# A change to a kernel

A Trainium2 kernel in Tile for eight cores. Each change is traced through the code before it is run; then its result is given, and at the end why.

## The inputs

From the reference program:

~~~python
kernel_name = 'mk_flamingo_gated_d1_seqx_r2_763abb'
~~~

The reference program's inputs, by name, type and shape, before any split over the cores:

~~~text
x: bfloat16 [16, 256, 2048]
ctx_1024: bfloat16 [16, 256, 512]
g_xattn: bfloat16 [1]
g_ffn: bfloat16 [1]
L0_xattn_Wq: bfloat16 [256, 256]
L0_xattn_Wk: bfloat16 [256, 256]
L0_xattn_Wv: bfloat16 [256, 256]
L0_xattn_Wskip: bfloat16 [256, 256]
L0_ffn_lora_A: bfloat16 [8, 16, 2048]
L0_ffn_lora_B: bfloat16 [8, 2048, 16]
L0_ffn_W: bfloat16 [2048, 2048]
L0_ffn_bias: bfloat16 [2048]
L0_ffn_lora_weights: bfloat16 [8]
~~~

## The kernel

This version passes the check below.

~~~python
import concourse.bass as bass
import concourse.tile as tile
from concourse import mybir
from concourse.libnrt import PhysicalAddress, get_dma_mask_from_physical, logical_to_physical_core_id
ALL = ("core_a", "core_b", "hbm")
BF = mybir.dt.bfloat16
F32 = mybir.dt.float32
ACT = mybir.ActivationFunctionType
ALU = mybir.AluOpType
AX = mybir.AxisListType
def input_shard_spec():
    return {
        "x": (ALL, None, None),
        "ctx_1024": (ALL, None, None),
        "L0_ffn_W": (ALL, None),
        "L0_ffn_lora_B": (None, ALL, None),
    }
def _phys(logical, node):
    return logical_to_physical_core_id(logical, node & 1, trn_type="TRN2")
def kernel(tc, ins, outs):
    nc = tc.nc
    out = outs[0]
    x, ctx = ins["x"], ins["ctx_1024"]
    P, N, M, C = 128, 2048, 512, 256
    NT, NCH = N // P, 4
    GROUPS = [list(range(8))]
    LO, HI = 2.0 ** -100, 2.0 ** 100
    QUARTERS = tuple((512 * k, 512) for k in range(4))
    PIECES = {(0, 0): QUARTERS, (0, 1): QUARTERS, (1, 0): QUARTERS,
              (1, 1): QUARTERS[:1] + tuple((256 * k, 256) for k in range(2, 8))}
    OWN = {k: {1: ((0, 1024),), 3: ((1024, 1024),)} for k in ((0, 0), (0, 1), (1, 0))}
    OWN[1, 1] = {2: ((0, 1024),), 5: ((1024, 768),), 6: ((1024 + 768, 256),)}
    from contextlib import ExitStack
    with ExitStack() as st:
        cst = st.enter_context(tc.sbuf_pool(name="cst", bufs=1))
        wrk = st.enter_context(tc.sbuf_pool(name="wrk", bufs=2))
        ps = st.enter_context(tc.psum_pool(name="ps", bufs=2))
        early = tc.sbuf_pool(name="early", bufs=1)
        ear = early.__enter__()
        xs = [[cst.tile([P, N], BF, name=f"xs{b}{t}") for t in range(2)] for b in range(2)]
        cx = [cst.tile([P, 2, M], BF, name=f"cx{b}") for b in range(2)]
        wq = ear.tile([P, 4, 2, C], BF, name="wq")
        small = cst.tile([P, 2], BF, name="small")
        Wsh = ear.tile([P, 2, N], BF, name="Wsh")
        la = ear.tile([P, N], BF, name="la")
        lb = ear.tile([P, 2, 8, 16], BF, name="lb")
        lw = ear.tile([8, 1], BF, name="lw")
        bb = cst.tile([P, N], BF, name="bb")
        def wload(eng, i, k):
            eng.dma_start(out=wq[:, i], in_=ins["L0_xattn_" + k][:, :].rearrange("(t p) c -> p t c", p=P))
        nc.gpsimd.dma_start(out=small[:, 0:1], in_=ins["g_xattn"][:].partition_broadcast(P))
        nc.gpsimd.dma_start(out=small[:, 1:2], in_=ins["g_ffn"][:].partition_broadcast(P))
        nc.gpsimd.dma_start(out=lw[:], in_=ins["L0_ffn_lora_weights"][:].rearrange("(n a) -> n a", a=1))
        for k in range(2):
            sl = slice(k * 1024, (k + 1) * 1024)
            nc.sync.dma_start(out=xs[0][0][:, sl], in_=x[0, 0:P, sl])
            nc.scalar.dma_start(out=xs[0][1][:, sl], in_=x[0, P:2 * P, sl])
        wload(nc.sync, 0, "Wq")
        wload(nc.scalar, 1, "Wk")
        nc.scalar.dma_start(out=cx[0][:], in_=ctx[0, :, :].rearrange("(t p) m -> p t m", p=P))
        wload(nc.sync, 2, "Wv")
        wload(nc.sync, 3, "Wskip")
        nc.sync.dma_start(out=Wsh[:], in_=ins["L0_ffn_W"][:, :].rearrange("(t p) n -> p t n", p=P))
        nc.sync.dma_start(out=la[:], in_=ins["L0_ffn_lora_A"][:, :, :].rearrange("n r d -> (n r) d"))
        for t in range(2):
            nc.sync.dma_start(out=lb[:, t], in_=ins["L0_ffn_lora_B"][:, t * P:(t + 1) * P, :].rearrange("n p r -> p n r"))
        nc.sync.dma_start(out=xs[1][0][:], in_=x[1, 0:P, :])
        nc.sync.dma_start(out=cx[1][:], in_=ctx[1, :, :].rearrange("(t p) m -> p t m", p=P))
        nc.sync.dma_start(out=xs[1][1][:], in_=x[1, P:2 * P, :])
        nc.sync.dma_start(out=bb[:], in_=ins["L0_ffn_bias"][:].partition_broadcast(P))
        identf = cst.tile([P, P], F32, name="identf")
        nc.gpsimd.memset(identf[:], 1.0)
        nc.gpsimd.affine_select(out=identf[:], in_=identf[:], compare_op=ALU.is_equal, fill=0.0, base=0,
                                pattern=[[-1, P]], channel_multiplier=1)
        ident = cst.tile([P, P], BF, name="ident")
        nc.gpsimd.tensor_copy(ident[:], identf[:])
        eye2 = cst.tile([P, 2, C], BF, name="eye2")
        nc.gpsimd.memset(eye2[:], 0.0)
        for t in range(2):
            nc.gpsimd.tensor_copy(eye2[:, t, t * P:(t + 1) * P], identf[:])
        nhalf = cst.tile([P, 2], F32, name="nhalf")
        nc.gpsimd.memset(nhalf[:], -0.5)
        onesc = cst.tile([P, 1], BF, name="onesc")
        nc.gpsimd.memset(onesc[:], 1.0)
        VT = [cst.tile([P, 4, C + 2], BF, name=f"VT{b}") for b in range(2)]
        for b in range(2):
            nc.gpsimd.memset(VT[b][:, :, C:C + 2], 1.0)
        th = cst.tile([P, 2], F32, name="th")
        nc.scalar.activation(th[:], nhalf[:], ACT.Exp)
        nc.scalar.activation(th[:], small[:, 0:2], ACT.Tanh)
        tx, tf = th[:, 0:1], th[:, 1:2]
        sel = ear.tile([8, P], BF, name="sel")
        nc.gpsimd.memset(sel[:], 2.0)
        nc.gpsimd.affine_select(out=sel[:], in_=sel[:], compare_op=ALU.is_ge, fill=0.0, base=0,
                                pattern=[[1, P]], channel_multiplier=-16)
        nc.gpsimd.affine_select(out=sel[:], in_=sel[:], compare_op=ALU.is_ge, fill=0.0, base=15,
                                pattern=[[-1, P]], channel_multiplier=16)
        zeros = ear.tile([P, 512], BF, name="zeros")
        nc.vector.memset(zeros[:], 0.0)
        def warm_up():
            pz = ps.tile([P, 512], F32, name="pz", tag="sk")
            for _ in range(12):
                nc.tensor.matmul(pz[:], zeros[:, 0:P], zeros[:], start=True, stop=True)
        AT = cst.tile([P, 2, C], BF, name="AT")
        wvT = cst.tile([P, 2, C], BF, name="wvT")
        wsT = cst.tile([P, 2, C], F32, name="wsT")
        def prep_keys_weight():
            pa = ps.tile([P, 2, 512], F32, name="pa", tag="e")
            for h in range(2):
                for t in range(2):
                    nc.tensor.matmul(pa[:, h, 0:C], wq[:, 1, t, h * P:(h + 1) * P], wq[:, 0, t, :], start=(t == 0), stop=(t == 1))
            nc.scalar.activation(AT[:], pa[:, :, 0:C], ACT.Copy, scale=1.0 / 16.0)
        def prep_weight(i, dst):
            pv = ps.tile([P, 2, C], BF, name="pv", tag="sk")
            for h in range(2):
                for t in range(2):
                    nc.tensor.transpose(pv[:, h, t * P:(t + 1) * P], wq[:, i, t, h * P:(h + 1) * P], ident[:])
            nc.scalar.activation(dst[:], pv[:], ACT.Identity, scale=tx)
        st1 = cst.tile([P, 4, 4, 6], F32, name="st1")
        mv = cst.tile([P, 4, 2], F32, name="mv")
        rr = cst.tile([P, 4], F32, name="rr")
        S = [cst.tile([P, 2, C], BF, name=f"S{b}") for b in range(2)]
        Kr = [cst.tile([P, 2, M], BF, name=f"Kr{b}") for b in range(2)]
        def prep_values(b):
            pv = ps.tile([P, 4, C], F32, name="pvv", tag="e")
            for mt in range(4):
                for h in range(2):
                    nc.tensor.matmul(pv[:, mt, :], cx[b][:, h, mt * P:(mt + 1) * P], wvT[:, h, :], start=(h == 0), stop=(h == 1))
            nc.scalar.copy(VT[b][:, :, 0:C], pv[:])
        def bn(b, t, k):
            nc.vector.bn_stats(st1[:, b * 2 + t, k, :], xs[b][t][:, k * 512:(k + 1) * 512])
        def rstd(b, t):
            i = b * 2 + t
            nc.vector.bn_aggr(mv[:, i, :], st1[:, i, :, :].rearrange("p a b -> p (a b)"))
            nc.vector.tensor_scalar(rr[:, i:i + 1], mv[:, i, 1:2], 1e-5, None, ALU.add)
            nc.gpsimd.tensor_tensor(rr[:, i:i + 1], rr[:, i:i + 1], nhalf[:, 0:1], ALU.pow)
        def centre(b, t):
            i = b * 2 + t
            nc.vector.tensor_scalar(xs[b][t][:], xs[b][t][:], mv[:, i, 0:1], None, ALU.subtract)
        def stats(b, t):
            for k in range(4):
                bn(b, t, k)
            rstd(b, t)
            centre(b, t)
        def prep_keys(b, t):
            i = b * 2 + t
            pk = ps.tile([P, M], F32, name="pk", tag="acc")
            for h in range(2):
                nc.tensor.matmul(pk[:], AT[:, h, t * P:(t + 1) * P], cx[b][:, h, :], start=(h == 0), stop=(h == 1))
            nc.scalar.activation(Kr[b][:, t, :], pk[:], ACT.Identity, scale=rr[:, i:i + 1])
        def prep_skip(b, t):
            i = b * 2 + t
            nc.vector.scalar_tensor_tensor(S[b][:, t, :], wsT[:, t, :], rr[:, i:i + 1], eye2[:, t, :], ALU.mult, ALU.add)
        Wt = cst.tile([P, 8, NT * C], BF, name="Wt")
        Wl = ear.tile([P, NT, C], BF, name="Wl")
        bT = ear.tile([P, C], BF, name="bT")
        sums = ear.tile([P, 3], F32, name="sums")
        nmean = ear.tile([P, 3], F32, name="nmean")
        junk = ear.tile([P, N], BF, name="junk")
        def ffn_sums():
            for t in range(2):
                nc.vector.tensor_scalar(junk[:], Wsh[:, t, :], 1.0, 0.0, ALU.mult, ALU.add, accum_out=sums[:, t:t + 1])
            nc.vector.tensor_scalar(junk[:], la[:], 1.0, 0.0, ALU.mult, ALU.add, accum_out=sums[:, 2:3])
            nc.vector.tensor_scalar(nmean[:], sums[:], 1.0 / N, None, ALU.mult)
        def ffn_centre():
            for t in range(2):
                nc.vector.tensor_scalar(Wsh[:, t, :], Wsh[:, t, :], nmean[:, t:t + 1], None, ALU.subtract)
            return nc.vector.tensor_scalar(la[:], la[:], nmean[:, 2:3], None, ALU.subtract).ins
        def ffn_lora():
            pb = ps.tile([P, C], BF, name="pb", tag="acc")
            for t in range(2):
                nc.tensor.transpose(pb[:, t * P:(t + 1) * P], lb[:, t].rearrange("p n r -> p (n r)"), ident[:])
            pq = ps.tile([P, 1], F32, name="pq", tag="sk")
            nc.tensor.matmul(pq[:], sel[:], lw[:], start=True, stop=True)
            coef = ear.tile([P, 1], F32, name="coef")
            nc.vector.tensor_copy(coef[:], pq[:])
            nc.vector.tensor_scalar(bT[:], pb[:], coef[:], None, ALU.mult)
        def prep_ffn(k0, k1):
            for k in range(k0, k1, 4):
                pw = ps.tile([P, 4, C], F32, name="pw", tag="e")
                for j in range(4):
                    sl = slice((k + j) * P, (k + j + 1) * P)
                    nc.tensor.matmul(pw[:, j, :], la[:, sl], bT[:], start=True, stop=False)
                    for t in range(2):
                        nc.tensor.matmul(pw[:, j, t * P:(t + 1) * P], Wsh[:, t, sl], ident[:], start=False, stop=(t == 1))
                nc.scalar.copy(Wl[:, k:k + 2, :], pw[:, 0:2, :])
                nc.vector.tensor_copy(Wl[:, k + 2:k + 4, :], pw[:, 2:4, :])
        def bias_rows():
            nc.vector.tensor_scalar(bb[:], bb[:], tf, None, ALU.mult)
        x1T = [cst.tile([P, NT, C], BF, name=f"x1T{b}") for b in range(2)]
        cnt = cst.tile([P, 2], F32, name="cnt")
        cntb = cst.tile([P, 2], BF, name="cntb")
        tot = cst.tile([1, 1], F32, name="tot")
        good = cst.tile([1, 1], mybir.dt.int32, name="good")
        RI = [cst.tile([P, NT], F32, name=f"RI{b}") for b in range(2)]
        def scores(b, ch):
            PT = wrk.tile([P, 4, 512], BF, name="PT")
            for m2 in range(2):
                e = ps.tile([P, 2, 512], F32, name="e", tag="e")
                for j in range(2):
                    for h in range(2):
                        nc.tensor.matmul(e[:, j, :], Kr[b][:, h, (2 * m2 + j) * P:(2 * m2 + j + 1) * P],
                                         xs[b][h][:, ch * 512:(ch + 1) * 512], start=(h == 0), stop=(h == 1))
                nc.scalar.activation(PT[:, 2 * m2:2 * m2 + 2, :], e[:], ACT.Exp)
            return PT
        def values(b, ch, PT):
            for j0 in (0, 2):
                sk = ps.tile([P, 2, C], F32, name="sk", tag="sk")
                for j in range(2):
                    sl = slice((ch * 4 + j0 + j) * P, (ch * 4 + j0 + j + 1) * P)
                    for h in range(2):
                        nc.tensor.matmul(sk[:, j, :], xs[b][h][:, sl], S[b][:, h, :], start=(h == 0), stop=(h == 1))
                for j in range(2):
                    nt = ch * 4 + j0 + j
                    acc = ps.tile([P, C + 1], F32, name="acc", tag="acc")
                    for mt in range(4):
                        nc.tensor.matmul(acc[:], PT[:, mt, (j0 + j) * P:(j0 + j + 1) * P], VT[b][:, mt, 0:C + 1],
                                         start=(mt == 0), stop=(mt == 3))
                    nc.vector.reciprocal(RI[b][:, nt:nt + 1], acc[:, C:C + 1])
                    tmp = wrk.tile([P, C], F32, name="tmp")
                    nc.scalar.activation(tmp[:], acc[:, 0:C], ACT.Identity, scale=RI[b][:, nt:nt + 1])
                    nc.vector.tensor_tensor(x1T[b][:, nt, :], sk[:, j, :], tmp[:], ALU.add)
        def flag(b):
            a = wrk.tile([P, NT], F32, name="fa")
            nc.vector.tensor_scalar(a[:], RI[b][:], LO, None, ALU.is_ge)
            nc.vector.scalar_tensor_tensor(a[:], RI[b][:], HI, a[:], ALU.is_le, ALU.mult, accum_out=cnt[:, b:b + 1])
        def flags():
            pc = ps.tile([1, 2], F32, name="pc", tag="e")
            nc.tensor.matmul(pc[:], onesc[:], cntb[:], start=True, stop=True)
            two = wrk.tile([1, 2], F32, name="two")
            nc.vector.tensor_scalar(two[:], pc[:], 1.0, 0.0, ALU.mult, ALU.add, accum_out=tot[:])
            nc.vector.tensor_copy(good[:], tot[:])
        def exact_attention(b):
            for nt in range(NT):
                sl = slice(nt * P, (nt + 1) * P)
                pe = ps.tile([P, M], F32, name="pe", tag="e")
                for h in range(2):
                    nc.tensor.matmul(pe[:], xs[b][h][:, sl], Kr[b][:, h, :], start=(h == 0), stop=(h == 1))
                nm = wrk.tile([P, 1], F32, name="nm")
                nc.vector.tensor_reduce(nm[:], pe[:], op=ALU.max, axis=AX.X, negate=True)
                p = wrk.tile([P, M], BF, name="p")
                rs = wrk.tile([P, 1], F32, name="rs")
                nc.scalar.activation(p[:], pe[:], ACT.Exp, bias=nm[:], accum_out=rs[:])
                ri = wrk.tile([P, 1], F32, name="ri")
                nc.vector.reciprocal(ri[:], rs[:])
                nc.vector.tensor_scalar(p[:], p[:], ri[:], None, ALU.mult)
                pt = ps.tile([P, 4, P], BF, name="pt", tag="acc")
                for mt in range(4):
                    nc.tensor.transpose(pt[:, mt, :], p[:, mt * P:(mt + 1) * P], ident[:])
                pts = wrk.tile([P, 4, P], BF, name="pts")
                nc.vector.tensor_copy(pts[:], pt[:])
                ac = ps.tile([P, C], F32, name="ac", tag="sk")
                for h in range(2):
                    nc.tensor.matmul(ac[:], xs[b][h][:, sl], S[b][:, h, :], start=(h == 0), stop=False)
                for mt in range(4):
                    nc.tensor.matmul(ac[:], pts[:, mt, :], VT[b][:, mt, 0:C], start=False, stop=(mt == 3))
                nc.scalar.copy(x1T[b][:, nt, :], ac[:])
        st2 = cst.tile([P, 4, 4, 6], F32, name="st2")
        mv2 = cst.tile([P, 4, 2], F32, name="mv2")
        s2 = cst.tile([P, 4], F32, name="s2")
        def ln2(b, t):
            i = b * 2 + t
            for k in range(4):
                pr = ps.tile([P, 512], BF, name="pr", tag="acc")
                for j in range(4):
                    nc.tensor.transpose(pr[:, j * P:(j + 1) * P], x1T[b][:, k * 4 + j, t * P:(t + 1) * P], ident[:])
                nc.vector.bn_stats(st2[:, i, k, :], pr[:])
                nc.vector.scalar_tensor_tensor(xs[b][t][:, k * 512:(k + 1) * 512], pr[:], mv[:, i, 0:1],
                                               bb[:, k * 512:(k + 1) * 512], ALU.add, ALU.add)
            nc.vector.bn_aggr(mv2[:, i, :], st2[:, i, :, :].rearrange("p a b -> p (a b)"))
            nc.vector.tensor_scalar(s2[:, i:i + 1], mv2[:, i, 1:2], 1e-5, None, ALU.add)
            if b:
                nc.scalar.activation(s2[:, i:i + 1], s2[:, i:i + 1], ACT.Sqrt)
                nc.vector.reciprocal(s2[:, i:i + 1], s2[:, i:i + 1])
            else:
                nc.gpsimd.tensor_tensor(s2[:, i:i + 1], s2[:, i:i + 1], nhalf[:, 0:1], ALU.pow)
            nc.vector.tensor_tensor(s2[:, i:i + 1], s2[:, i:i + 1], tf, ALU.mult)
        obs = {}
        def ffn_mm(b, t, c0, n, pf=None):
            if pf is None:
                pf = ps.tile([P, n], F32, name="pf", tag="sk")
            oc = c0 // 512
            for kt in range(NT):
                rhs = (Wt[:, 2 * oc:2 * oc + 2, kt * C:(kt + 1) * C] if n == 512 else
                       Wt[:, c0 // C, kt * C + c0 % C:kt * C + c0 % C + n])
                nc.tensor.matmul(pf[:], x1T[b][:, kt, t * P:(t + 1) * P], rhs, start=(kt == 0), stop=(kt == NT - 1))
            return pf
        def ffn_out(b, t, c0, n, pf):
            i = b * 2 + t
            if (b, t, c0 // 1024) not in obs:
                obs[b, t, c0 // 1024] = cst.tile([P, 1024], BF, name=f"ob{t}{c0 // 1024}", tag=f"ob{t}{c0 // 1024}")
            nc.vector.scalar_tensor_tensor(obs[b, t, c0 // 1024][:, c0 % 1024:c0 % 1024 + n], pf[:], s2[:, i:i + 1],
                                           xs[b][t][:, c0:c0 + n], ALU.mult, ALU.add)
        def ffn(b, t, oc, parts=(512,)):
            c0 = oc * 512
            for n in parts:
                ffn_out(b, t, c0, n, ffn_mm(b, t, c0, n))
                c0 += n
        def gather(b, t, land):
            def piece(c0, n):
                return obs[b, t, c0 // 1024][:, c0 % 1024:c0 % 1024 + n]
            rows = out[:, :, :].rearrange("(q b) c n -> b c q n", b=2)[b, t * P:(t + 1) * P]
            pieces = PIECES[b, t]
            with tc.collective(replica_groups=GROUPS, shared_outs=[land[:]], sems=len(pieces), stream=f"g{b}{t}") as cc:
                for arm in tc.SwitchCoreId([mybir.EngineType.Pool, mybir.EngineType.SP], n=256):
                    r = arm.logical % 8
                    l0 = arm.logical - r
                    if r:
                        tgt = PhysicalAddress.from_phys(_phys(l0, arm.node_id_4))
                        mask = get_dma_mask_from_physical(arm.pa.phys, tgt.phys)
                        for i, (c0, n) in enumerate(pieces):
                            cc.remote_dma(land[:, r - 1, c0:c0 + n], piece(c0, n), remote_sem=cc.sems[i],
                                          pid=tgt.pnc, routing_id=tgt.rid, dma_engine_mask=mask)
                    else:
                        cc.wait_entry_barrier(synchronizes=[land[:]])
                        inc = sum(bin(get_dma_mask_from_physical(_phys(l0 + q, arm.node_id_4), arm.pa.phys)).count("1")
                                  for q in range(1, 8))
                        for i, (c0, n) in enumerate(pieces):
                            for c1, m in OWN[b, t].get(i, ()):
                                nc.sync.dma_start(out=rows[:, 0, c1:c1 + m], in_=piece(c1, m))
                            cc.wait_inc(cc.sems[i], inc, acquire=[land[:, :, c0:c0 + n]])
                            nc.sync.dma_start(out=rows[:, 1:8, c0:c0 + n], in_=land[:, :, c0:c0 + n])
        PT = [[None] * NCH for _ in range(2)]
        ET = mybir.EngineType
        with tc.manual_schedule(engines={ET.PE, ET.Activation, ET.DVE}):
            warm_up()
            prep_keys_weight()
            prep_weight(2, wvT)
            for k in (0, 1):
                for t in range(2):
                    bn(0, t, 2 * k)
                    bn(0, t, 2 * k + 1)
                    if k:
                        rstd(0, t)
            centre(0, 0)
            centre(0, 1)
            prep_keys(0, 0)
            prep_keys(0, 1)
            prep_values(0)
            prep_weight(3, wsT)
            prep_skip(0, 0)
            prep_skip(0, 1)
            PT[0][0] = scores(0, 0)
            ffn_sums()
            PT[0][1] = scores(0, 1)
            values(0, 0, PT[0][0])
            ffn_lora()
            centred = ffn_centre()
            PT[0][2] = scores(0, 2)
            prep_ffn(0, 16)
        values(0, 1, PT[0][1])
        with tc.collective(replica_groups=GROUPS, shared_outs=[Wt[:]], sems=1) as cc:
            inc = cc.remote_dma_broadcast_einops(Wt[:], Wl[:].rearrange("p k c -> p (k c)"), remote_sem=cc.sems[0],
                                                 repeat="R p f -> S p R f")
            cc.wait_inc(cc.sems[0], inc, acquire=[Wt[:]])
        with tc.issue_after(centred):
            stats(1, 0)
        PT[0][3] = scores(0, 3)
        values(0, 2, PT[0][2])
        with tc.issue_after(centred):
            stats(1, 1)
        for t in range(2):
            prep_keys(1, t)
            prep_skip(1, t)
        prep_values(1)
        PT[1][0] = scores(1, 0)
        values(0, 3, PT[0][3])
        flag(0)
        with tc.issue_after(centred):
            bias_rows()
        early.__exit__(None, None, None)
        lpool = st.enter_context(tc.sbuf_pool(name="lpool", bufs=1))
        land = [lpool.tile([P, 7, N], BF, name=f"land{t}") for t in range(2)]
        for ch in range(NCH):
            if ch + 1 < NCH:
                PT[1][ch + 1] = scores(1, ch + 1)
            values(1, ch, PT[1][ch])
        flag(1)
        nc.vector.tensor_copy(cntb[:], cnt[:])
        ln2(0, 0)
        ffn(0, 0, 0)
        flags()
        ffn(0, 0, 1, parts=(256, 256))
        v = nc.values_load(good[0:1, 0:1], min_val=0, max_val=2 * N)
        with tc.If(v < 2 * N):
            nc.sync.dma_start(out=xs[0][0][:], in_=x[0, 0:P, :])
            centre(0, 0)
            for b in range(2):
                exact_attention(b)
            ln2(0, 0)
            ffn(0, 0, 0)
            ffn(0, 0, 1)
        ffn(0, 0, 2)
        ln2(0, 1)
        ffn(0, 0, 3)
        ln2(1, 0)
        gather(0, 0, land[0])
        for oc in range(4):
            ffn(0, 1, oc)
            if oc == 1:
                ln2(1, 1)
        gather(0, 1, land[1])
        for oc in range(4):
            ffn(1, 0, oc)
        gather(1, 0, land[0])
        for oc in range(4):
            ffn(1, 1, oc, parts=(512,) if oc == 0 else (256, 256))
        gather(1, 1, land[1])
~~~

## The check

Each version is built for the chip and then run in the instruction-level simulator with its race detector on. The run must end, and the outputs must be finite and agree with the reference within bounds. A version can fail by a data race, a semaphore race, a deadlock, NaN or inf, wrong values, a read of memory that it has not written, or a refusal by the build. The simulator fills memory that was never written with NaN and refuses most reads of bytes that still belong to an earlier tile. Tile gives a tile its slot at its first write; tiles of one tag take their slots in the order in which the code first writes them, while other ready work may be reordered; a deadlock over slots is found when the kernel is built.

## Change 1, to the kernel above

~~~diff
--- before.py
+++ after.py
@@ -25,20 +25,18 @@
     NT, NCH = N // P, 4
     GROUPS = [list(range(8))]
     LO, HI = 2.0 ** -100, 2.0 ** 100
-    QUARTERS = tuple((512 * k, 512) for k in range(4))
-    PIECES = {(0, 0): QUARTERS, (0, 1): QUARTERS, (1, 0): QUARTERS,
-              (1, 1): QUARTERS[:1] + tuple((256 * k, 256) for k in range(2, 8))}
-    OWN = {k: {1: ((0, 1024),), 3: ((1024, 1024),)} for k in ((0, 0), (0, 1), (1, 0))}
-    OWN[1, 1] = {2: ((0, 1024),), 5: ((1024, 768),), 6: ((1024 + 768, 256),)}
     from contextlib import ExitStack
     with ExitStack() as st:
         cst = st.enter_context(tc.sbuf_pool(name="cst", bufs=1))
-        wrk = st.enter_context(tc.sbuf_pool(name="wrk", bufs=2))
         ps = st.enter_context(tc.psum_pool(name="ps", bufs=2))
-        early = tc.sbuf_pool(name="early", bufs=1)
+        midp, wrkp = tc.sbuf_pool(name="mid", bufs=1), tc.sbuf_pool(name="wrk", bufs=2)
+        mid, wrk = midp.__enter__(), wrkp.__enter__()
+        early = tc.sbuf_pool(name="early", bufs=1, side="right")
         ear = early.__enter__()
+        psep = tc.psum_pool(name="pse", bufs=2)
+        pse = psep.__enter__()
         xs = [[cst.tile([P, N], BF, name=f"xs{b}{t}") for t in range(2)] for b in range(2)]
-        cx = [cst.tile([P, 2, M], BF, name=f"cx{b}") for b in range(2)]
+        cx = [mid.tile([P, 2, M], BF, name=f"cx{b}") for b in range(2)]
         wq = ear.tile([P, 4, 2, C], BF, name="wq")
         small = cst.tile([P, 2], BF, name="small")
         Wsh = ear.tile([P, 2, N], BF, name="Wsh")
@@ -68,13 +66,13 @@
         nc.sync.dma_start(out=cx[1][:], in_=ctx[1, :, :].rearrange("(t p) m -> p t m", p=P))
         nc.sync.dma_start(out=xs[1][1][:], in_=x[1, P:2 * P, :])
         nc.sync.dma_start(out=bb[:], in_=ins["L0_ffn_bias"][:].partition_broadcast(P))
-        identf = cst.tile([P, P], F32, name="identf")
+        identf = mid.tile([P, P], F32, name="identf")
         nc.gpsimd.memset(identf[:], 1.0)
         nc.gpsimd.affine_select(out=identf[:], in_=identf[:], compare_op=ALU.is_equal, fill=0.0, base=0,
                                 pattern=[[-1, P]], channel_multiplier=1)
         ident = cst.tile([P, P], BF, name="ident")
         nc.gpsimd.tensor_copy(ident[:], identf[:])
-        eye2 = cst.tile([P, 2, C], BF, name="eye2")
+        eye2 = mid.tile([P, 2, C], BF, name="eye2")
         nc.gpsimd.memset(eye2[:], 0.0)
         for t in range(2):
             nc.gpsimd.tensor_copy(eye2[:, t, t * P:(t + 1) * P], identf[:])
@@ -82,7 +80,7 @@
         nc.gpsimd.memset(nhalf[:], -0.5)
         onesc = cst.tile([P, 1], BF, name="onesc")
         nc.gpsimd.memset(onesc[:], 1.0)
-        VT = [cst.tile([P, 4, C + 2], BF, name=f"VT{b}") for b in range(2)]
+        VT = [mid.tile([P, 4, C + 2], BF, name=f"VT{b}") for b in range(2)]
         for b in range(2):
             nc.gpsimd.memset(VT[b][:, :, C:C + 2], 1.0)
         th = cst.tile([P, 2], F32, name="th")
@@ -101,11 +99,11 @@
             pz = ps.tile([P, 512], F32, name="pz", tag="sk")
             for _ in range(12):
                 nc.tensor.matmul(pz[:], zeros[:, 0:P], zeros[:], start=True, stop=True)
-        AT = cst.tile([P, 2, C], BF, name="AT")
-        wvT = cst.tile([P, 2, C], BF, name="wvT")
-        wsT = cst.tile([P, 2, C], F32, name="wsT")
+        AT = mid.tile([P, 2, C], BF, name="AT")
+        wvT = mid.tile([P, 2, C], BF, name="wvT")
+        wsT = mid.tile([P, 2, C], F32, name="wsT")
         def prep_keys_weight():
-            pa = ps.tile([P, 2, 512], F32, name="pa", tag="e")
+            pa = pse.tile([P, 2, 512], F32, name="pa", tag="e")
             for h in range(2):
                 for t in range(2):
                     nc.tensor.matmul(pa[:, h, 0:C], wq[:, 1, t, h * P:(h + 1) * P], wq[:, 0, t, :], start=(t == 0), stop=(t == 1))
@@ -119,10 +117,10 @@
         st1 = cst.tile([P, 4, 4, 6], F32, name="st1")
         mv = cst.tile([P, 4, 2], F32, name="mv")
         rr = cst.tile([P, 4], F32, name="rr")
-        S = [cst.tile([P, 2, C], BF, name=f"S{b}") for b in range(2)]
-        Kr = [cst.tile([P, 2, M], BF, name=f"Kr{b}") for b in range(2)]
+        S = [mid.tile([P, 2, C], BF, name=f"S{b}") for b in range(2)]
+        Kr = [mid.tile([P, 2, M], BF, name=f"Kr{b}") for b in range(2)]
         def prep_values(b):
-            pv = ps.tile([P, 4, C], F32, name="pvv", tag="e")
+            pv = pse.tile([P, 4, C], F32, name="pvv", tag="e")
             for mt in range(4):
                 for h in range(2):
                     nc.tensor.matmul(pv[:, mt, :], cx[b][:, h, mt * P:(mt + 1) * P], wvT[:, h, :], start=(h == 0), stop=(h == 1))
@@ -151,8 +149,8 @@
         def prep_skip(b, t):
             i = b * 2 + t
             nc.vector.scalar_tensor_tensor(S[b][:, t, :], wsT[:, t, :], rr[:, i:i + 1], eye2[:, t, :], ALU.mult, ALU.add)
-        Wt = cst.tile([P, 8, NT * C], BF, name="Wt")
-        Wl = ear.tile([P, NT, C], BF, name="Wl")
+        Wl = mid.tile([P, 7, 8, P], BF, name="Wl")
+        WtA = cst.tile([P, 8, 4 * 1024], BF, name="WtA")
         bT = ear.tile([P, C], BF, name="bT")
         sums = ear.tile([P, 3], F32, name="sums")
         nmean = ear.tile([P, 3], F32, name="nmean")
@@ -177,14 +175,22 @@
             nc.vector.tensor_scalar(bT[:], pb[:], coef[:], None, ALU.mult)
         def prep_ffn(k0, k1):
             for k in range(k0, k1, 4):
-                pw = ps.tile([P, 4, C], F32, name="pw", tag="e")
+                pw = pse.tile([P, 4, C], F32, name="pw", tag="e")
                 for j in range(4):
                     sl = slice((k + j) * P, (k + j + 1) * P)
                     nc.tensor.matmul(pw[:, j, :], la[:, sl], bT[:], start=True, stop=False)
                     for t in range(2):
                         nc.tensor.matmul(pw[:, j, t * P:(t + 1) * P], Wsh[:, t, sl], ident[:], start=False, stop=(t == 1))
-                nc.scalar.copy(Wl[:, k:k + 2, :], pw[:, 0:2, :])
-                nc.vector.tensor_copy(Wl[:, k + 2:k + 4, :], pw[:, 2:4, :])
+                for eng, a in ((nc.scalar.copy, 0), (nc.vector.tensor_copy, 2)):
+                    kk = k % 8 + a
+                    dst = Wl[:, 0:6:5, kk:kk + 2, :] if k < 8 else Wl[:, 2:4, kk:kk + 2, :]
+                    eng(dst.rearrange("p h k o -> p k h o"), pw[:, a:a + 2, :].rearrange("p k (h o) -> p k h o", h=2))
+                if k == 4:
+                    nc.vector.tensor_tensor(Wl[:, 1], Wl[:, 5], Wl[:, 0], ALU.subtract)
+        def block_sums():
+            nc.vector.tensor_tensor(Wl[:, 4], Wl[:, 3], Wl[:, 1], ALU.subtract)
+            nc.vector.tensor_tensor(Wl[:, 5], Wl[:, 3], Wl[:, 5], ALU.subtract)
+            nc.vector.tensor_tensor(Wl[:, 6], Wl[:, 2], Wl[:, 4], ALU.subtract)
         def bias_rows():
             nc.vector.tensor_scalar(bb[:], bb[:], tf, None, ALU.mult)
         x1T = [cst.tile([P, NT, C], BF, name=f"x1T{b}") for b in range(2)]
@@ -196,7 +202,7 @@
         def scores(b, ch):
             PT = wrk.tile([P, 4, 512], BF, name="PT")
             for m2 in range(2):
-                e = ps.tile([P, 2, 512], F32, name="e", tag="e")
+                e = pse.tile([P, 2, 512], F32, name="e", tag="e")
                 for j in range(2):
                     for h in range(2):
                         nc.tensor.matmul(e[:, j, :], Kr[b][:, h, (2 * m2 + j) * P:(2 * m2 + j + 1) * P],
@@ -225,7 +231,7 @@
             nc.vector.tensor_scalar(a[:], RI[b][:], LO, None, ALU.is_ge)
             nc.vector.scalar_tensor_tensor(a[:], RI[b][:], HI, a[:], ALU.is_le, ALU.mult, accum_out=cnt[:, b:b + 1])
         def flags():
-            pc = ps.tile([1, 2], F32, name="pc", tag="e")
+            pc = ps.tile([1, 2], F32, name="pc", tag="acc")
             nc.tensor.matmul(pc[:], onesc[:], cntb[:], start=True, stop=True)
             two = wrk.tile([1, 2], F32, name="two")
             nc.vector.tensor_scalar(two[:], pc[:], 1.0, 0.0, ALU.mult, ALU.add, accum_out=tot[:])
@@ -233,12 +239,12 @@
         def exact_attention(b):
             for nt in range(NT):
                 sl = slice(nt * P, (nt + 1) * P)
-                pe = ps.tile([P, M], F32, name="pe", tag="e")
+                pe = ps.tile([P, M], F32, name="pe", tag="acc")
                 for h in range(2):
                     nc.tensor.matmul(pe[:], xs[b][h][:, sl], Kr[b][:, h, :], start=(h == 0), stop=(h == 1))
                 nm = wrk.tile([P, 1], F32, name="nm")
                 nc.vector.tensor_reduce(nm[:], pe[:], op=ALU.max, axis=AX.X, negate=True)
-                p = wrk.tile([P, M], BF, name="p")
+                p = wrk.tile([P, M], BF, name="p", tag="tmp")
                 rs = wrk.tile([P, 1], F32, name="rs")
                 nc.scalar.activation(p[:], pe[:], ACT.Exp, bias=nm[:], accum_out=rs[:])
                 ri = wrk.tile([P, 1], F32, name="ri")
@@ -247,7 +253,7 @@
                 pt = ps.tile([P, 4, P], BF, name="pt", tag="acc")
                 for mt in range(4):
                     nc.tensor.transpose(pt[:, mt, :], p[:, mt * P:(mt + 1) * P], ident[:])
-                pts = wrk.tile([P, 4, P], BF, name="pts")
+                pts = wrk.tile([P, 4, P], BF, name="pts", tag="tmp")
                 nc.vector.tensor_copy(pts[:], pt[:])
                 ac = ps.tile([P, C], F32, name="ac", tag="sk")
                 for h in range(2):
@@ -258,68 +264,99 @@
         st2 = cst.tile([P, 4, 4, 6], F32, name="st2")
         mv2 = cst.tile([P, 4, 2], F32, name="mv2")
         s2 = cst.tile([P, 4], F32, name="s2")
-        def ln2(b, t):
-            i = b * 2 + t
-            for k in range(4):
-                pr = ps.tile([P, 512], BF, name="pr", tag="acc")
-                for j in range(4):
-                    nc.tensor.transpose(pr[:, j * P:(j + 1) * P], x1T[b][:, k * 4 + j, t * P:(t + 1) * P], ident[:])
-                nc.vector.bn_stats(st2[:, i, k, :], pr[:])
-                nc.vector.scalar_tensor_tensor(xs[b][t][:, k * 512:(k + 1) * 512], pr[:], mv[:, i, 0:1],
-                                               bb[:, k * 512:(k + 1) * 512], ALU.add, ALU.add)
+        def ln2_unit(b, t, k):
+            i = b * 2 + t
+            pr = ps.tile([P, 512], BF, name="pr", tag="acc")
+            for j in range(4):
+                nc.tensor.transpose(pr[:, j * P:(j + 1) * P], x1T[b][:, k * 4 + j, t * P:(t + 1) * P], ident[:])
+            nc.vector.bn_stats(st2[:, i, k, :], pr[:])
+            nc.vector.scalar_tensor_tensor(xs[b][t][:, k * 512:(k + 1) * 512], pr[:], mv[:, i, 0:1],
+                                           bb[:, k * 512:(k + 1) * 512], ALU.add, ALU.add)
+        def ln2_scale(b, t):
+            i = b * 2 + t
             nc.vector.bn_aggr(mv2[:, i, :], st2[:, i, :, :].rearrange("p a b -> p (a b)"))
             nc.vector.tensor_scalar(s2[:, i:i + 1], mv2[:, i, 1:2], 1e-5, None, ALU.add)
-            if b:
-                nc.scalar.activation(s2[:, i:i + 1], s2[:, i:i + 1], ACT.Sqrt)
-                nc.vector.reciprocal(s2[:, i:i + 1], s2[:, i:i + 1])
+            nc.scalar.activation(s2[:, i:i + 1], s2[:, i:i + 1], ACT.Sqrt)
+            nc.vector.reciprocal(s2[:, i:i + 1], s2[:, i:i + 1])
+            nc.vector.tensor_tensor(s2[:, i:i + 1], s2[:, i:i + 1], tf, ALU.mult)
+        def ln2(b, t):
+            for k in range(4):
+                ln2_unit(b, t, k)
+            ln2_scale(b, t)
+        SB = [None, None]
+        def sums_12(b):
+            h = x1T[b]
+            nc.vector.tensor_tensor(SB[b][:, 0], h[:, 0:8, P:C], h[:, 8:16, P:C], ALU.add)
+            nc.vector.tensor_tensor(SB[b][:, 1], SB[b][:, 0], h[:, 0:8, 0:P], ALU.subtract)
+        def sums_34(b):
+            h = x1T[b]
+            nc.vector.tensor_tensor(SB[b][:, 2], h[:, 8:16, 0:P], SB[b][:, 1], ALU.subtract)
+            nc.vector.tensor_tensor(h[:, 0:8, P:C], h[:, 0:8, 0:P], h[:, 0:8, P:C], ALU.subtract)
+        SLOT = {1: 0, 2: 2, 3: 3, 4: 6, 5: 1, 6: 4, 7: 5}
+        U = {}
+        def left(b, p, kt):
+            if p in (3, 5, 6):
+                return SB[b][:, {3: 2, 5: 0, 6: 1}[p], kt, :]
+            r, hi = {1: (0, 0), 2: (1, 0), 4: (1, 1), 7: (0, 1)}[p]
+            return x1T[b][:, 8 * r + kt, hi * P:(hi + 1) * P]
+        def product(blk, p):
+            b, q0, nq = blk
+            pool, tag = {1: (psf, "a"), 2: (ps, "sk"), 5: (psf, "c"), 6: (psf, "a"), 7: (psf, "c"), 3: (ps, "sk"), 4: (psf, "a")}[p]
+            bank = pool.tile([P, nq * P], F32, name="fp", tag=tag)
+            s0 = SLOT[p]
+            W = WtA[:, q0:q0 + nq, s0 * 1024:(s0 + 1) * 1024] if s0 < 4 else WtB[:, q0:q0 + nq, (s0 - 4) * 1024:(s0 - 3) * 1024]
+            for kt in range(8):
+                nc.tensor.matmul(bank[:], left(b, p, kt), W[:, :, kt * P:(kt + 1) * P], start=(kt == 0), stop=(kt == 7))
+            def add(t, h, src):
+                i = b * 2 + t
+                o = xs[b][t][:, q0 * C:(q0 + nq) * C].rearrange("p (q h o) -> p h q o", h=2, o=P)[:, h]
+                nc.vector.scalar_tensor_tensor(o, src[:].rearrange("p (q o) -> p q o", o=P), s2[:, i:i + 1], o, ALU.mult, ALU.add)
+            if p == 1:
+                if blk not in U:
+                    U[blk] = cst.tile([P, nq * P], F32, name="u", tag="u", bufs=2)
+                nc.scalar.copy(U[blk][:], bank[:])
+                add(0, 0, U[blk])
+            elif p == 2:
+                add(0, 0, bank)
+            elif p == 5:
+                add(0, 1, bank)
+                add(1, 1, bank)
+            elif p == 6:
+                nc.vector.tensor_tensor(U[blk][:], U[blk][:], bank[:], ALU.add)
+                add(0, 1, U[blk])
+            elif p == 7:
+                nc.vector.tensor_tensor(U[blk][:], U[blk][:], bank[:], ALU.add)
+                add(1, 1, U[blk])
+                add(1, 0, U[blk])
+            elif p == 3:
+                add(0, 1, bank)
             else:
-                nc.gpsimd.tensor_tensor(s2[:, i:i + 1], s2[:, i:i + 1], nhalf[:, 0:1], ALU.pow)
-            nc.vector.tensor_tensor(s2[:, i:i + 1], s2[:, i:i + 1], tf, ALU.mult)
-        obs = {}
-        def ffn_mm(b, t, c0, n, pf=None):
-            if pf is None:
-                pf = ps.tile([P, n], F32, name="pf", tag="sk")
-            oc = c0 // 512
-            for kt in range(NT):
-                rhs = (Wt[:, 2 * oc:2 * oc + 2, kt * C:(kt + 1) * C] if n == 512 else
-                       Wt[:, c0 // C, kt * C + c0 % C:kt * C + c0 % C + n])
-                nc.tensor.matmul(pf[:], x1T[b][:, kt, t * P:(t + 1) * P], rhs, start=(kt == 0), stop=(kt == NT - 1))
-            return pf
-        def ffn_out(b, t, c0, n, pf):
-            i = b * 2 + t
-            if (b, t, c0 // 1024) not in obs:
-                obs[b, t, c0 // 1024] = cst.tile([P, 1024], BF, name=f"ob{t}{c0 // 1024}", tag=f"ob{t}{c0 // 1024}")
-            nc.vector.scalar_tensor_tensor(obs[b, t, c0 // 1024][:, c0 % 1024:c0 % 1024 + n], pf[:], s2[:, i:i + 1],
-                                           xs[b][t][:, c0:c0 + n], ALU.mult, ALU.add)
-        def ffn(b, t, oc, parts=(512,)):
-            c0 = oc * 512
-            for n in parts:
-                ffn_out(b, t, c0, n, ffn_mm(b, t, c0, n))
-                c0 += n
-        def gather(b, t, land):
-            def piece(c0, n):
-                return obs[b, t, c0 // 1024][:, c0 % 1024:c0 % 1024 + n]
-            rows = out[:, :, :].rearrange("(q b) c n -> b c q n", b=2)[b, t * P:(t + 1) * P]
-            pieces = PIECES[b, t]
-            with tc.collective(replica_groups=GROUPS, shared_outs=[land[:]], sems=len(pieces), stream=f"g{b}{t}") as cc:
+                add(1, 0, bank)
+        def products(blk, ps_):
+            for p in ps_:
+                product(blk, p)
+        def gather(b, name, base, pieces, own, lands):
+            rows = [out[:, :, :].rearrange("(q b) c n -> b c q n", b=2)[b, t * P:(t + 1) * P] for t in range(2)]
+            with tc.collective(replica_groups=GROUPS, shared_outs=[a[:] for a in lands], sems=len(pieces), stream=name) as cc:
                 for arm in tc.SwitchCoreId([mybir.EngineType.Pool, mybir.EngineType.SP], n=256):
                     r = arm.logical % 8
                     l0 = arm.logical - r
                     if r:
                         tgt = PhysicalAddress.from_phys(_phys(l0, arm.node_id_4))
                         mask = get_dma_mask_from_physical(arm.pa.phys, tgt.phys)
-                        for i, (c0, n) in enumerate(pieces):
-                            cc.remote_dma(land[:, r - 1, c0:c0 + n], piece(c0, n), remote_sem=cc.sems[i],
+                        for i, (t, c0, n) in enumerate(pieces):
+                            cc.remote_dma(lands[t][:, r - 1, c0 - base:c0 - base + n], xs[b][t][:, c0:c0 + n], remote_sem=cc.sems[i],
                                           pid=tgt.pnc, routing_id=tgt.rid, dma_engine_mask=mask)
                     else:
-                        cc.wait_entry_barrier(synchronizes=[land[:]])
+                        cc.wait_entry_barrier(synchronizes=[a[:] for a in lands])
                         inc = sum(bin(get_dma_mask_from_physical(_phys(l0 + q, arm.node_id_4), arm.pa.phys)).count("1")
                                   for q in range(1, 8))
-                        for i, (c0, n) in enumerate(pieces):
-                            for c1, m in OWN[b, t].get(i, ()):
-                                nc.sync.dma_start(out=rows[:, 0, c1:c1 + m], in_=piece(c1, m))
-                            cc.wait_inc(cc.sems[i], inc, acquire=[land[:, :, c0:c0 + n]])
-                            nc.sync.dma_start(out=rows[:, 1:8, c0:c0 + n], in_=land[:, :, c0:c0 + n])
+                        for i, (t, c0, n) in enumerate(pieces):
+                            for t1, c1, m in own.get(i, ()):
+                                nc.sync.dma_start(out=rows[t1][:, 0, c1:c1 + m], in_=xs[b][t1][:, c1:c1 + m])
+                            land = lands[t][:, :, c0 - base:c0 - base + n]
+                            cc.wait_inc(cc.sems[i], inc, acquire=[land])
+                            nc.sync.dma_start(out=rows[t][:, 1:8, c0:c0 + n], in_=land)
         PT = [[None] * NCH for _ in range(2)]
         ET = mybir.EngineType
         with tc.manual_schedule(engines={ET.PE, ET.Activation, ET.DVE}):
@@ -348,11 +385,19 @@
             centred = ffn_centre()
             PT[0][2] = scores(0, 2)
             prep_ffn(0, 16)
+        block_sums()
         values(0, 1, PT[0][1])
-        with tc.collective(replica_groups=GROUPS, shared_outs=[Wt[:]], sems=1) as cc:
-            inc = cc.remote_dma_broadcast_einops(Wt[:], Wl[:].rearrange("p k c -> p (k c)"), remote_sem=cc.sems[0],
-                                                 repeat="R p f -> S p R f")
-            cc.wait_inc(cc.sems[0], inc, acquire=[Wt[:]])
+        early.__exit__(None, None, None)
+        wtb = st.enter_context(tc.sbuf_pool(name="wtb", bufs=1, side="right"))
+        WtB = wtb.tile([P, 8, 3 * 1024], BF, name="WtB")
+        with tc.collective(replica_groups=GROUPS, shared_outs=[WtA[:], WtB[:]], sems=2) as cc:
+            for k, (a, z, dst) in enumerate(((0, 4, WtA), (4, 7, WtB))):
+                inc = cc.remote_dma_broadcast_einops(dst[:], Wl[:, a:z].rearrange("p s k o -> p (s k o)"), remote_sem=cc.sems[k],
+                                                     repeat="R p f -> S p R f")
+                if k == 0:
+                    inc0 = inc
+            cc.wait_inc(cc.sems[0], inc0, acquire=[WtA[:]])
+            cc.wait_inc(cc.sems[1], inc, acquire=[WtB[:]])
         with tc.issue_after(centred):
             stats(1, 0)
         PT[0][3] = scores(0, 3)
@@ -368,41 +413,71 @@
         flag(0)
         with tc.issue_after(centred):
             bias_rows()
-        early.__exit__(None, None, None)
-        lpool = st.enter_context(tc.sbuf_pool(name="lpool", bufs=1))
-        land = [lpool.tile([P, 7, N], BF, name=f"land{t}") for t in range(2)]
+        SB[0] = cst.tile([P, 3, 8, P], BF, name="SB0")
+        units = [(0, k) for k in range(4)] + [(1, k) for k in range(2)]
         for ch in range(NCH):
+            for _ in range(2):
+                if units:
+                    ln2_unit(0, *units.pop(0))
             if ch + 1 < NCH:
                 PT[1][ch + 1] = scores(1, ch + 1)
+            if ch == 3:
+                ln2_scale(0, 0)
+                sums_12(0)
             values(1, ch, PT[1][ch])
+        psep.__exit__(None, None, None)
+        psf = st.enter_context(tc.psum_pool(name="psf", bufs=2))
         flag(1)
         nc.vector.tensor_copy(cntb[:], cnt[:])
-        ln2(0, 0)
-        ffn(0, 0, 0)
+        b0 = [(0, 4 * g, 4) for g in range(2)]
+        product(b0[0], 1)
         flags()
-        ffn(0, 0, 1, parts=(256, 256))
+        ln2_unit(0, 1, 2)
+        ln2_unit(0, 1, 3)
+        ln2_scale(0, 1)
+        products(b0[0], (2, 5))
         v = nc.values_load(good[0:1, 0:1], min_val=0, max_val=2 * N)
         with tc.If(v < 2 * N):
-            nc.sync.dma_start(out=xs[0][0][:], in_=x[0, 0:P, :])
-            centre(0, 0)
+            for t in range(2):
+                nc.sync.dma_start(out=xs[0][t][:], in_=x[0, t * P:(t + 1) * P, :])
+                centre(0, t)
             for b in range(2):
                 exact_attention(b)
             ln2(0, 0)
-            ffn(0, 0, 0)
-            ffn(0, 0, 1)
-        ffn(0, 0, 2)
-        ln2(0, 1)
-        ffn(0, 0, 3)
+            ln2(0, 1)
+            sums_12(0)
+            products(b0[0], (1, 2, 5))
+        sums_34(0)
+        products(b0[1], (1, 2, 5))
+        wrkp.__exit__(None, None, None)
+        midp.__exit__(None, None, None)
+        lpool = st.enter_context(tc.sbuf_pool(name="lpool", bufs=1))
+        land = [lpool.tile([P, 7, 1024], BF, name=f"land{t}") for t in range(3)]
+        SB[1] = SB[0]
+        def full(b, g, k):
+            c0 = 1024 * g
+            gather(b, f"g{b}{g}", c0, [(t, c0 + 512 * i, 512) for t in range(2) for i in range(2)],
+                   {1: [(0, c0, 1024)], 3: [(1, c0, 1024)]}, [land[k % 3], land[(k + 1) % 3]])
+        products(b0[0], (6, 3, 7))
         ln2(1, 0)
-        gather(0, 0, land[0])
-        for oc in range(4):
-            ffn(0, 1, oc)
-            if oc == 1:
-                ln2(1, 1)
-        gather(0, 1, land[1])
-        for oc in range(4):
-            ffn(1, 0, oc)
-        gather(1, 0, land[0])
-        for oc in range(4):
-            ffn(1, 1, oc, parts=(512,) if oc == 0 else (256, 256))
-        gather(1, 1, land[1])
+        product(b0[1], 6)
+        product(b0[0], 4)
+        full(0, 0, 0)
+        ln2(1, 1)
+        products(b0[1], (7, 3))
+        b1 = (1, 0, 4)
+        sums_12(1)
+        product(b1, 1)
+        product(b0[1], 4)
+        full(0, 1, 2)
+        sums_34(1)
+        products(b1, (2, 6, 5, 7, 3))
+        last = [(1, 4, 2), (1, 6, 1), (1, 7, 1)]
+        product(b1, 4)
+        full(1, 0, 4)
+        for blk in last:
+            products(blk, (1, 2, 6, 5, 7, 3, 4))
+        parts = [(1024, 512), (1536, 256), (1792, 256)]
+        gather(1, "g11", 1024, [(t, c0, n) for c0, n in parts for t in range(2)],
+               {2: [(t, 1024, 512) for t in range(2)], 4: [(t, 1536, 256) for t in range(2)], 5: [(0, 1792, 256), (1, 1792, 256)]},
+               [land[0], land[1]])
~~~

### Trace

1. The hunks, in order.
 - Pools: `QUARTERS`, `PIECES` and `OWN` go. `mid` and `wrk` sit above `cst`, `early` moves to `side="right"`, and tag `e` moves to PSUM pool `pse`.
 - `cx`, `identf`, `eye2`, `VT`, `AT`, `wvT`, `wsT`, `S`, `Kr` move to `mid`.
 - `Wl` becomes [P,7,8,P] in `mid`. `Wt` becomes `WtA` (4 slots) and `WtB` (3 slots, right side).
 - `prep_ffn` writes half blocks, and `block_sums` is new.
 - `pc` and `pe` take tag `acc`; `p` and `pts` take tag `tmp`.
 - `ln2` is split and batch 0 uses Sqrt. `sums_12`, `sums_34`, `left` and `product` replace `ffn`. Outputs accumulate in `xs`.
 - `gather` uses `xs` and three half-width `land` tiles. The broadcast has two semaphores.
 - The main sequence is reordered, with early pool exits.

2. Weight slots. With `k=0`, `0:6:5` names slots 0 and 5, and `kk` is 0 and 2; with `k=4` it is 4 and 6. So slot 0 = B11 and slot 5 = B12. With k=8 and 12, `2:4` gives slot 2 = B21 and slot 3 = B22. Both copy operands are [P,2,2,128]. At `k == 4`, slot 1 = B12-B11, after all eight rows of both are written. `block_sums` gives slot 4 = B22-B12+B11, slot 5 = B22-B12 (its old B12 is no longer needed) and slot 6 = B21-slot 4. All seven slots are written before the broadcast.

3. Left factors. A11 is `h[:, 0:8, 0:P]`, A12 is rows 8:16 low, A21 is rows 0:8 high, A22 is rows 8:16 high. SB0 = A21+A22, SB1 = SB0-A11, SB2 = A12-SB1, and A21 becomes A11-A21. `left` gives p=7 (0,1), the overwritten A21, and p=4 (1,1), A22.

4. Do the seven products rebuild the result? P1+P2 enters (0,0), which is C11. (0,1) gets P5, U=P1+P6 and P3: C12. (1,1) gets P5 and U+P7: C22. (1,0) gets U+P7 and P4, where slot 6 has the negated sign, so addition is right: C21. Each `add(t, ...)` scales by `s2` of its own row half, per partition. The algebra is correct.

5. Indices. `W[:, :, kt * P:...]` is [P,4,128], 512 columns, one 2 KiB bank. Slot stride 1024 = 8*128 matches `p (s k o)`. Slots 4, 5, 6 map to WtB 0, 1, 2. The `xs` view `p (q h o)` places core q's column half h at 256q+128h. For the last block q0=7, nq=1: columns 1792 to 2047, inside the tile.

6. Is A21 destroyed too early? `sums_34(0)` follows `ln2_unit(0,1,2)`, `ln2_unit(0,1,3)` and the `If` with its own `ln2(0, 1)`. `sums_34(1)` follows `ln2(1,1)` and `sums_12(1)`. `SB[1]` is the same tile: `sums_12(1)` overwrites SB0 and SB1 after P5 and P6 of both batch-0 blocks, and SB2 is overwritten after P3 of both. Tile's tracked write-after-read dependency holds each overwrite for its readers.

7. The loop over `ch`: ch 0 takes units (0,0),(0,1); ch 1 (0,2),(0,3); ch 2 (1,0),(1,1); ch 3 none, then `ln2_scale(0, 0)` with all four statistics. `values(0, 3)` and `bias_rows()` come before the first unit. P1 reads the ready `s2` of t=0; P5 needs t=1, given by `ln2_scale(0, 1)` before `products(b0[0], (2, 5))`.

8. The `If`. Both halves of `xs[0]` have been overwritten, and both are reloaded and centred. `xs[1]` is untouched until `ln2(1, 0)`. `Kr`, `S`, `VT` and `wrk` are still open. Products 1, 2, 5 of the one block already done are redone after `sums_12(0)`, and P1 rewrites U by copy, so nothing counts twice.

9. U, two slots: b0[0] and b0[1] fill them. `b1` takes the first slot again after `products(b0[0], (6, 3, 7))`; (1,4,2) needs b0[1]'s last read at P7, earlier in the code. (1,6,1) and (1,7,1) follow likewise. No slot cycle arises.

10. PSUM: `ps` has sk 2 + acc 2 = 4 banks; `pse` has 2 tiles of 4 KiB = 4 banks. Total 8. After `psep.__exit__`, `psf` has a 2 + c 2 = 4. Every later user of `e` was retagged. In `exact_attention`, `pe` and `pt` alternate on `acc`; `pe` is done before `pt` is read out.

11. SBUF in bytes, with small tiles rounded to 32.
 - cst: xs 16384, ident 256, bb 4096, st1 and st2 768, WtA 65536, x1T 16384, RI 128, U 4096, SB 6144, twelve small tiles 384: 114176.
 - mid: cx 4096, identf 512, eye2 1024, VT 4160, AT, wvT and wsT 4096, S 2048, Kr 4096, Wl 14336: 34368.
 - wrk: 2*(4096+1024+64+128) = 10624.
 - WtB: 49152.
 The sum is 208320. The Trainium skill, SBUF page, gives 224 KiB minus 16 KiB scratch, about 208 KiB; about 4,500 bytes remain. Late: 114176+49152+43008 = 206336, which fits too. Early right side, about 23000, is below WtB.

12. Pool exits. Is an `early` tile used after its moved exit? `wq`, `Wsh`, `la`, `bT`, `sel`, `junk` end inside the manual block, and `Wl`, the broadcast source, is in `mid`. Peers write WtB over those bytes; `shared_outs=[WtA[:], WtB[:]]` declares both, as `land` over released bytes did. `wrk` exits before `mid`, last in first out, and neither is used in new code afterwards.

13. Broadcast. `inc0` belongs to sems[0] and WtA, the last `inc` to sems[1] and WtB. Separate semaphores stop one transfer from filling the other's count.

14. Gathers. Lands are (0,1), (2,0), (1,2), (0,1). Reuse of land[0] in the second gather is covered by `shared_outs=[a[:] for a in lands]`. Block columns are complete first: P4 of b0[0] precedes `full(0, 0, 0)`, P4 of b0[1] precedes `full(0, 1, 2)`, P4 of b1 precedes `full(1, 0, 4)`. Final offsets `c0 - base` are 0, 512, 768, the last ending at 1024. Own rows cover 1024 to 2047 for both t. Pieces 6, semaphores 6.

15. Operands. U += bank has one PSUM input. The in-place `add` and `h = A11 - A21` alias element for element. All tiles start at partition 0, so no quadrant mismatch. No GpSimd instruction touches PSUM.

16. Rounding. `xs` is bf16 and is rounded up to four more times per quadrant, and the block sums are bf16 too. Partial sums exceed the final term by a small factor. The error is likely a fraction of a percent to one percent of the ffn term, but the bound is not printed.

17. Weighing: no ordering, slot, space or index fault was found. The riskiest new access is the remote write of WtB over released `early` bytes, closed by `shared_outs=[WtA[:], WtB[:]]`. What remains is bf16 loss from the seven-product scheme and the margin of about 4,500 bytes. The forecast is a pass.

Verdict before the run: it passes the check (chance of passing: 77 in 100).

### Result

The version passed the check.

## Why change 1 passed

A near version read memory that it had not written, or went out of bounds:

~~~text
concourse.bass_interp.WorkerFailure: Worker process crashed during simulation: 1 (exit code 1), 3 (exit code 1), 4 (exit code 1), 6 (exit code 1), 7 (exit code 1), 8 (exit code 1)
Worker 1 raised RuntimeError: Attempt to read data for sbuf tensor u_1914 (id: 263) accessed memory that's uninitialized
(The other workers' errors are in this exception's `raised`, and on stderr.)
~~~

From that version to this one:

~~~diff
--- before.py
+++ after.py
@@ -313,5 +313,6 @@
                 nc.vector.scalar_tensor_tensor(o, src[:].rearrange("p (q o) -> p q o", o=P), s2[:, i:i + 1], o, ALU.mult, ALU.add)
             if p == 1:
-                U[blk] = cst.tile([P, nq * P], F32, name="u", tag="u", bufs=2)
+                if blk not in U:
+                    U[blk] = cst.tile([P, nq * P], F32, name="u", tag="u", bufs=2)
                 nc.scalar.copy(U[blk][:], bank[:])
                 add(0, 0, U[blk])
~~~

The easiest break was the product 1 accumulator around the `If`. `product(b0[0], 1)` runs before it and `products(b0[0], (1, 2, 5))` again inside it; after the join, `products(b0[0], (6, 3, 7))` reads `U[blk]`. Python traces the arm whether or not the core takes it. With `if blk not in U:` the arm copies into the same tile, so the name is bound to written bytes on both paths: the first copy when the arm is skipped, the second when it runs.

The near version lacked that line. Tracing the arm rebound `U[blk]` to a second `u` tile, and with `bufs=2` that can be the other slot. Its only copy sits in the arm. A core that skips the arm never writes it, and product 6 then reads it. The message names `u_1914` as "uninitialized"; that this is the arm's tile, and that the crashed workers skipped the arm, is likely, since no instruction pair is printed.

The deciding rule comes from the code and the message: a tile read after a runtime branch must be written on every path. The rest of the seven-product scheme is consistent: weight slots, left factors, and `sums_34(0)` after the `If`. The path with the arm taken is likely not run.

On a chip. No chip run of this version is shown, and a pass in the simulator leaves that open.

The trace in hindsight. Steps 3, 4 and 8 carried the right forecast, but the real risk was closed only in part. Step 8 says "P1 rewrites U by copy" and step 9 says "b0[0] and b0[1] fill them". Both are true only through `if blk not in U:`, which neither quotes, and neither considers the arm being skipped.

Step 16 is false in "rounded up to four more times per quadrant": `add` writes the (0,1) quadrant three times (products 5, 6, 3) and each other quadrant twice, so three is the maximum. Its error size was a guess.

Step 11's totals, 208320 and 206336 bytes, recount correctly. The result settles the doubts over bf16 loss for these inputs and the margin of about 4,500 bytes for the build.

To carry over. When a traced helper that creates a tile and stores it in a Python dictionary is called again inside a runtime `If`, check which tile the name holds after the join and that it was written with the arm skipped as well as taken.
